# A change to a kernel

A Trainium2 kernel in Tile for eight cores. Each change is traced through the code before it is run; then its result is given, and at the end why.

## The inputs

From the reference program:

~~~python
kernel_name = 'mk_early_fusion_d1_tok_img768_r4_edd465'
~~~

The reference program's inputs, by name, type and shape, before any split over the cores:

~~~text
x: bfloat16 [32, 112, 112, 3]
txt: bfloat16 [32, 32, 192]
L0_tok_gamma: bfloat16 [3840]
L0_tok_beta: bfloat16 [3840]
L0_tok_W: bfloat16 [3840, 192]
L0_tok_b: bfloat16 [192]
L0_attn_w_qkv: bfloat16 [576, 192]
L0_attn_w_proj: bfloat16 [192, 192]
L0_attn_b_proj: bfloat16 [192]
L0_ffn_ln1_g: bfloat16 [192]
L0_ffn_ln1_b: bfloat16 [192]
L0_ffn_qkv_w: bfloat16 [576, 192]
L0_ffn_proj_w: bfloat16 [192, 192]
L0_ffn_proj_b: bfloat16 [192]
L0_ffn_ln2_g: bfloat16 [192]
L0_ffn_ln2_b: bfloat16 [192]
L0_ffn_gate_w: bfloat16 [8, 192]
L0_ffn_gate_b: bfloat16 [8]
L0_ffn_w1: bfloat16 [8, 768, 192]
L0_ffn_b1: bfloat16 [8, 768]
L0_ffn_w2: bfloat16 [8, 192, 768]
L0_ffn_b2: bfloat16 [8, 192]
~~~

## The kernel

This version passes the check below.

~~~python
import concourse.bass as bass
import concourse.tile as tile
from concourse import mybir
F32 = mybir.dt.float32
BF = mybir.dt.bfloat16
HF = mybir.dt.float16
ALU = mybir.AluOpType
ACT = mybir.ActivationFunctionType
AX = mybir.AxisListType
PSUM = bass.MemoryType.PSUM
GROUPS = [list(range(8))]
NT = 108
def input_shard_spec():
    s8 = ("core_a", "core_b", "hbm")
    return {
        "x": (s8, None, None, None),
        "txt": (s8, None, None),
        "L0_ffn_w1": (s8, None, None),
        "L0_ffn_w2": (s8, None, None),
    }
def dram_ap(t, offset, dims):
    base = t[tuple(slice(None) for _ in t.shape)]
    return bass.AP(tensor=base.tensor, offset=base.offset + offset, ap=[list(d) for d in dims])
def kernel(tc, ins, outs):
    nc = tc.nc
    out = outs[0]
    with tc.tile_pool(name="sb", bufs=1) as sb, \
         tc.tile_pool(name="wk", bufs=2) as wk:
        cur = {}
        def psum(**sizes):
            for k_ in reversed(list(cur)):
                cur.pop(k_)[0].__exit__(None, None, None)
            for k_, (n_, b_) in sizes.items():
                g_ = tc.tile_pool(name=f"ps_{k_}", bufs=b_, space=PSUM, reuse_waits="tile")
                cur[k_] = (g_, g_.__enter__(), n_)
        def pt_(k_, dt):
            _, pool, n_ = cur[k_]
            w_ = 512 if dt == F32 else 1024
            return pool.tile([128, w_] if n_ == 1 else [128, n_, w_], dt, name=f"t_{k_}", tag=k_)
        def big(dt=F32):
            return pt_("big", dt)
        def one(dt=F32):
            return pt_("one", dt)
        psum(tp=(1, 3), wp=(1, 3), one=(1, 2))
        xc = sb.tile([28, 7, 16, 48], BF, name="xc")
        xlr = sb.tile([28, 7, 2, 16, 3], BF, name="xlr")
        E = sb.tile([128, 384], BF, name="E")
        gam, bet = ins["L0_tok_gamma"], ins["L0_tok_beta"]
        gb = sb.tile([128, 2, 2, 15], BF, name="gb")
        wt = sb.tile([128, 2, 2880], BF, name="wt")
        wr = sb.tile([112, 2, 192], BF, name="wr")
        gr = sb.tile([112, 2], BF, name="gr")
        tokT = sb.tile([128, 8, 256], BF, name="tokT")
        tv = tokT[:].rearrange("p t (b c) -> p t b c", b=4)
        ones = sb.tile([128, 128], BF, name="ones")
        epst = sb.tile([128, 2], F32, name="epst")
        x = ins["x"]
        W = ins["L0_tok_W"]
        RW = 2880
        SORD = (3, 4, 0, 1, 2)
        EV = mybir.EngineType
        man = tc.manual_schedule()
        man.__enter__()
        def load_x(eng, w):
            eng.dma_start(out=xc[:, w, :, :], in_=dram_ap(x, 48 * w, [[16 * 336, 28], [336, 16], [1, 48]]))
        def load_w(eng, s):
            eng.dma_start(out=wt[:, :, s * 576:s * 576 + 576], in_=dram_ap(W, s * 576, [[RW, 128], [128 * RW, 2], [1, 576]]))
        nc.vector.memset(E[:], 0.0)
        nc.sync.dma_start(out=gb[:, :, 0, :], in_=dram_ap(gam, 0, [[15, 128], [1920, 2], [1, 15]]))
        nc.gpsimd.affine_select(out=E[:, 128:256], in_=E[:, 128:256], compare_op=ALU.not_equal, fill=1.0,
                                base=0, pattern=[[-1, 128]], channel_multiplier=1)
        for w, eng in enumerate((nc.sync, nc.scalar, nc.sync, nc.scalar, nc.sync, nc.scalar, nc.sync)):
            load_x(eng, w)
        nc.gpsimd.memset(wr[:, 1, :], 0.0)
        nc.gpsimd.memset(gr[:], 0.0)
        nc.gpsimd.memset(tv[:, :, :, 49:64], 0.0)
        nc.gpsimd.memset(tokT[:, 7, :], 0.0)
        for s in SORD:
            load_w(nc.gpsimd, s)
        nc.sync.dma_start(out=gb[:, :, 1, :], in_=dram_ap(bet, 0, [[15, 128], [1920, 2], [1, 15]]))
        ring = [(0, 0, 3, 240), (0, 48, 231, 240), (1, 0, 9, 15), (1, 64, 3612, 15)]
        for n, (a, p0, off, st) in enumerate(ring):
            nc.gpsimd.dma_start(out=gr[p0:p0 + 48, a:a + 1], in_=dram_ap(gam, off, [[st, 16], [1, 3], [1, 1]]))
            nc.sync.dma_start(out=wr[p0:p0 + 48, a, :], in_=dram_ap(W, off * 192, [[st * 192, 16], [192, 3], [1, 192]]))
        h = sb.tile([81, 4, 192], F32, name="h")
        nc.gpsimd.dma_start(out=h[49:81, :, :], in_=ins["txt"][:, :, :].rearrange("b t d -> t b d"))
        bt = sb.tile([1, 192], BF, name="bt")
        def row(v):
            return v[:].rearrange("(o d) -> o d", o=1)
        nc.gpsimd.dma_start(out=bt[:], in_=row(ins["L0_tok_b"]))
        wnat = [sb.tile([96, 8, 192], BF, name=f"wnat{a}") for a in range(2)]
        wvp = [sb.tile([97, 2, 384], HF, name=f"wvp{a}") for a in range(2)]
        wqk = [sb.tile([97, 2, 24, 32], HF, name=f"wqk{a}") for a in range(2)]
        pb = sb.tile([97, 2, 192], BF, name="pb")
        def load_wnat(a):
            qn, pn = (("L0_attn_w_qkv", "L0_attn_w_proj"), ("L0_ffn_qkv_w", "L0_ffn_proj_w"))[a]
            nc.sync.dma_start(out=wnat[a][:, 0:6, :], in_=ins[qn][:, :].rearrange("(i p) c -> p i c", p=96))
            nc.sync.dma_start(out=wnat[a][:, 6:8, :], in_=ins[pn][:, :].rearrange("(i p) c -> p i c", p=96))
        load_wnat(0)
        w1n = sb.tile([128, 6, 192], BF, name="w1n")
        nc.sync.dma_start(out=w1n[:], in_=ins["L0_ffn_w1"][0, :, :].rearrange("(i p) c -> p i c", p=128))
        w2n = sb.tile([96, 2, 768], BF, name="w2n")
        nc.sync.dma_start(out=w2n[:], in_=ins["L0_ffn_w2"][0, :, :].rearrange("(i p) c -> p i c", p=96))
        load_wnat(1)
        for a, n in enumerate(("L0_attn_b_proj", "L0_ffn_proj_b")):
            nc.gpsimd.dma_start(out=pb[96:97, a, :], in_=row(ins[n]))
        vec = sb.tile([12, 192], BF, name="vec")
        for i, n in enumerate(("L0_ffn_ln1_g", "L0_ffn_ln1_b", "L0_ffn_ln2_g", "L0_ffn_ln2_b")):
            nc.sync.dma_start(out=vec[i:i + 1, :], in_=row(ins[n]))
        nc.sync.dma_start(out=vec[4:12, :], in_=ins["L0_ffn_gate_w"][:, :])
        b1n = sb.tile([48, 128], BF, name="b1n")
        nc.sync.dma_start(out=b1n[:], in_=ins["L0_ffn_b1"][:, :].rearrange("e (i p) -> (e i) p", p=128))
        gtb = sb.tile([1, 8], BF, name="gtb")
        nc.sync.dma_start(out=gtb[:], in_=row(ins["L0_ffn_gate_b"]))
        b2s = sb.tile([8, 192], BF, name="b2s")
        nc.sync.dma_start(out=b2s[:], in_=ins["L0_ffn_b2"][:, :])
        ident = E[:, 128:256]
        def sh(d):
            return E[:, 128 + d:256 + d]
        nc.vector.memset(ones[:], 1.0)
        nc.vector.memset(epst[:, 0:1], 1e-3)
        nc.vector.memset(epst[:, 1:2], 1e-5)
        nc.vector.memset(xlr[:, 0, 0, :, :], 0.0)
        nc.vector.memset(xlr[:, 6, 1, :, :], 0.0)
        nc.scalar.preload_act_table_set("natural_log_exp_and_others")
        shr = sb.tile([128, 2, 128], BF, name="shr")
        nc.vector.tensor_copy(shr[:, 0, :], sh(1))
        nc.vector.memset(shr[:, 0, 15:128:16], 0.0)
        nc.vector.tensor_copy(shr[:, 1, :], sh(-1))
        nc.vector.memset(shr[:, 1, 0:128:16], 0.0)
        ih = sb.tile([128, 128], HF, name="ih")
        nc.vector.tensor_copy(ih[:], ident)
        q32 = sb.tile([128, 2], F32, name="q32")
        q32b = sb.tile([128, 2], BF, name="q32b")
        for u in range(2):
            nc.vector.tensor_reduce(out=q32[:, u:u + 1], in_=ident[:, u:128:32], axis=AX.X, op=ALU.add)
        nc.vector.tensor_copy(q32b[:], q32[:])
        gbf = sb.tile([128, 2, 15], F32, name="gbf")
        nc.vector.tensor_copy(gbf[:], gb[:, :, 0, :])
        warm = pt_("wp", F32)
        def dummy(k):
            for _ in range(k):
                nc.tensor.matmul(warm[:, 0:384], lhsT=E[:, 0:128], rhs=E[:], start=True, stop=True)
        dummy(2)
        ml_ps = one()
        for j in range(2):
            mm = [ident, shr[:, 0, :], shr[:, 1, :], sh(16), sh(-16), (sh(-112), sh(112))[j]]
            for n, m in enumerate(mm):
                nc.tensor.matmul(ml_ps[:, j:j + 1], lhsT=m, rhs=ones[:, 0:1], start=(n == 0), stop=(n == len(mm) - 1))
        dummy(8)
        mlr = sb.tile([128, 3], BF, name="mlr")
        nc.gpsimd.memset(mlr[:, 2:3], 1.0)
        D = sb.tile([128, 30, 128], HF, name="D")
        Dw = sb.tile([128, 6, 256], HF, name="Dw")
        wide = {}
        tps = [pt_("tp", BF) for _ in range(3)]
        tp2 = tps[2]
        KP = [128] * 6 + [96, 112]
        xcf = xc[:].rearrange("p w r f -> p w (r f)")
        xlf = xlr[:].rearrange("p w a r f -> p w (a r f)")
        tk = tv[:, :, :, 0:49].rearrange("p t b (k w) -> p t b k w", k=7)
        sqT = sb.tile([128, 8, 256], BF, name="sqT")
        def tsrc(P0, P1, t):
            return tps[t // 3][P0:P1, (t % 3) * 196:(t % 3) * 196 + 196].rearrange("p (w b k) -> p b k w", w=7, b=4)
        def tpo(P, t, w):
            return tps[t // 3][0:P, (t % 3) * 196 + w * 28:(t % 3) * 196 + w * 28 + 28]
        def build(n, s, j, c):
            g = gbf[:, j, s * 3 + c:s * 3 + c + 1]
            if (s, j) == (3, 1):
                o, src = Dw[:, c, :], E[:, 16:272]
                wide[(s, j, c)] = (Dw[:, c, 128:256], Dw[:, c, 0:128])
            elif (s, j) == (4, 0):
                o, src = Dw[:, 3 + c, :], E[:, 112:368]
                wide[(s, j, c)] = (Dw[:, 3 + c, 0:128], Dw[:, 3 + c, 128:256])
            else:
                o = D[:, n, :]
                src = (ident, shr[:, 0, :], shr[:, 1, :], sh(16), sh(-16))[s]
                wide[(s, j, c)] = (o, None)
            if n % 3 == 2:
                nc.scalar.activation(out=o, in_=src, func=ACT.Copy, scale=g)
            else:
                nc.vector.tensor_scalar(o, src, g, None, op0=ALU.mult)
        border = [(s, j, c) for s in SORD for j in range(2) for c in range(3)]
        for n in range(0, 21):
            build(n, *border[n])
        nc.vector.tensor_copy(mlr[:, 0:2], ml_ps[:, 0:2])
        nc.vector.tensor_copy(xlr[:, 1:7, 0, :, :], xc[:, 0:6, :, 45:48])
        nc.vector.tensor_copy(xlr[:, 0:6, 1, :, :], xc[:, 1:7, :, 0:3])
        for w in range(7):
            for t in range(6):
                o0 = (t // 3) * 384 + t % 3
                nc.tensor.transpose(tpo(128, t, w), xcf[:, w, o0:o0 + 382:3], ident[0:28, 0:28])
            dummy(2)
        for w in range(7):
            nc.tensor.transpose(tpo(96, 6, w), xlf[:, w, :], ident[0:28, 0:28])
        for w in range(7):
            nc.tensor.transpose(tpo(48, 7, w), xc[:, w, 15, :], ident[0:28, 0:28])
            nc.tensor.transpose(tp2[64:112, 196 + w * 28:224 + w * 28], xc[:, w, 0, :], ident[0:28, 0:28])
        for t in (0, 1, 2):
            nc.vector.tensor_copy(tk[:, t], tsrc(0, 128, t))
        for t in (3, 4, 5):
            nc.scalar.copy(tk[:, t], tsrc(0, 128, t))
        nc.vector.tensor_copy(tk[0:96, 6], tsrc(0, 96, 6))
        nc.vector.tensor_copy(tk[0:48, 7, :, 1:7, :], tsrc(0, 48, 7)[:, :, 0:6, :])
        nc.vector.tensor_copy(tk[64:112, 7, :, 0:6, :], tsrc(64, 112, 7)[:, :, 1:7, :])
        for n in range(21, 30):
            build(n, *border[n])
        nc.scalar.activation(out=sqT[:, 0:3, :], in_=tokT[:, 0:3, :], func=ACT.Square)
        nc.vector.tensor_tensor(out=sqT[:, 3:6, :], in0=tokT[:, 3:6, :], in1=tokT[:, 3:6, :], op=ALU.mult)
        nc.vector.tensor_tensor(out=sqT[0:96, 6, :], in0=tokT[0:96, 6, :], in1=tokT[0:96, 6, :], op=ALU.mult)
        nc.vector.tensor_tensor(out=sqT[0:112, 7, :], in0=tokT[0:112, 7, :], in1=tokT[0:112, 7, :], op=ALU.mult)
        weff = sb.tile([128, 8, 192], HF, name="weff")
        wp = [pt_("wp", F32) for _ in range(3)]
        def wchunk(s, j, c):
            return wt[:, j, s * 576 + c * 192:s * 576 + c * 192 + 192]
        def wpo(j, c):
            t = 3 * j + c
            return wp[t // 2][:, (t % 2) * 192:(t % 2) * 192 + 192]
        grf = sb.tile([112, 2], F32, name="grf")
        nc.gpsimd.tensor_copy(grf[:], gr[:])
        nc.gpsimd.tensor_scalar(weff[0:96, 6, :], wr[0:96, 0, :], grf[0:96, 0:1], None, op0=ALU.mult)
        nc.gpsimd.tensor_scalar(weff[0:112, 7, :], wr[:, 1, :], grf[:, 1:2], None, op0=ALU.mult)
        bw_ps = one()
        cnt = [0]
        def fold(s):
            for j in range(2):
                for c in range(3):
                    m, mx = wide[(s, j, c)]
                    t = 3 * j + c
                    nc.tensor.matmul(wpo(j, c), lhsT=m, rhs=wchunk(s, j, c), start=(s == SORD[0] and t % 2 == 0), stop=(s == SORD[4] and t % 2 == 1))
                    if mx is not None:
                        pend.append((j, c, s, mx))
            if s == SORD[1]:
                for j, c, s_, mx in pend:
                    nc.tensor.matmul(wpo(1 - j, c), lhsT=mx, rhs=wchunk(s_, j, c), start=False, stop=False)
        def bgsum(s):
            if s == SORD[0]:
                nc.tensor.matmul(bw_ps[:, 0:192], lhsT=E[:, 0:128], rhs=wchunk(s, 0, 0), start=True, stop=False)
            for j in range(2):
                for c in range(3):
                    g = cnt[0] % 4
                    cnt[0] += 1
                    nc.tensor.matmul(bw_ps[32 * g:32 * g + 2, 0:192], lhsT=gb[:, j, :, s * 3 + c], rhs=wchunk(s, j, c), start=False, stop=(cnt[0] > 26 and g > 0))
        pend = []
        fold(SORD[0])
        fold(SORD[1])
        bgsum(SORD[0])
        bgsum(SORD[1])
        st_ps = one()
        stv = st_ps[:, 0:4].rearrange("p (i u) -> p i u", i=2)
        fold(SORD[2])
        for i in range(2):
            for u, src in enumerate((tokT, sqT)):
                for t in range(8):
                    nc.tensor.matmul(stv[:, i, u:u + 1], lhsT=src[0:KP[t], t, 128 * i:128 * i + 128], rhs=mlr[0:KP[t], t // 3:t // 3 + 1],
                                     start=(t == 0), stop=(t == 7))
        fold(SORD[3])
        bgsum(SORD[2])
        bgsum(SORD[3])
        fold(SORD[4])
        def rstd(o, v, eps):
            nc.scalar.activation(out=o, in_=v, func=ACT.Ln, bias=eps, scale=1.0)
            return nc.scalar.activation(out=o, in_=o, func=ACT.Exp, scale=-0.5)
        m2 = sb.tile([128, 2, 2], F32, name="m2")
        nc.vector.tensor_scalar(m2[:], stv, 1.0 / 3840, None, op0=ALU.mult)
        pst = sb.tile([128, 4, 2], F32, name="pst")
        nc.vector.tensor_tensor(out=pst[:, 0, :], in0=m2[:, :, 0], in1=m2[:, :, 0], op=ALU.mult)
        nc.vector.tensor_tensor(out=pst[:, 1, :], in0=m2[:, :, 1], in1=pst[:, 0, :], op=ALU.subtract)
        rstd(pst[:, 2, :], pst[:, 1, :], epst[:, 0:1])
        nc.vector.scalar_tensor_tensor(out=pst[:, 3, :], in0=m2[:, :, 0], scalar=-1.0, in1=pst[:, 2, :], op0=ALU.mult, op1=ALU.mult)
        for b in range(3):
            (nc.vector.tensor_copy, nc.scalar.copy, nc.vector.tensor_copy)[b](
                weff[:, 2 * b:2 * b + 2, :], wp[b][:, 0:384].rearrange("p (t d) -> p t d", t=2))
        bgsum(SORD[4])
        nc.tensor.matmul(bw_ps[0:2, 0:192], lhsT=E[0:1, 127:129], rhs=bt[:], start=False, stop=True)
        bw = sb.tile([128, 192], HF, name="bw")
        nc.scalar.copy(bw[:], bw_ps[:, 0:192])
        mps = []
        cw_ps = None
        cbs = sb.tile([128, 192], F32, name="cbs")
        q1 = sb.tile([128, 2, 192], F32, name="q1")
        for i in range(2):
            mp = pt_("tp", F32)
            for t in (6, 7, 0, 1, 2, 3, 4, 5):
                nc.tensor.matmul(mp[:, 0:192], lhsT=tokT[0:KP[t], t, 128 * i:128 * i + 128], rhs=weff[0:KP[t], t, :],
                                 start=(t == 6), stop=(t == 5))
            mps.append(mp)
            if i == 0:
                cw_ps = pt_("tp", F32)
                for u in range(2):
                    nc.tensor.matmul(cw_ps[:, u * 192:u * 192 + 192], lhsT=q32b[:, u:u + 1].to_broadcast([128, 128]), rhs=bw[:], start=True, stop=True)
                nc.scalar.copy(cbs[:], cw_ps[:, 192:384])
                for u in range(2):
                    nc.vector.scalar_tensor_tensor(out=q1[:, u, :], in0=cw_ps[:, 0:192], scalar=pst[:, 3, u:u + 1], in1=cbs[:], op0=ALU.mult, op1=ALU.add)
        for i in range(2):
            for q in range(2):
                r = slice(64 * q, 64 * q + 49)
                nc.vector.scalar_tensor_tensor(out=h[0:49, 2 * i + q, :], in0=mps[i][r, 0:192], scalar=pst[r, 2, i:i + 1], in1=q1[r, i, :],
                                               op0=ALU.mult, op1=ALU.add)
        for a in range(2):
            nc.gpsimd.memset(wqk[a][:], 0.0)
            nc.gpsimd.memset(wqk[a][96:97, 1, 12:24, 16:17], 1.0)
            nc.gpsimd.tensor_copy(wvp[a][96:97, 1, 192:384], pb[96:97, a, :])
        nm = [sb.tile([81, 6, 2, 2, 32], HF, name=f"nm{p}") for p in range(2)]
        for p in range(2):
            nc.gpsimd.memset(nm[p][:], 0.0)
        vaug = sb.tile([81, 4, 12, 17], HF, name="vaug")
        nc.gpsimd.memset(vaug[:], 1.0)
        zT = sb.tile([97, 2, 324], HF, name="zT")
        nc.gpsimd.memset(zT[96:97, :, :], 1.0)
        oT = sb.tile([97, 2, 324], HF, name="oT")
        nc.gpsimd.memset(oT[96:97, :, :], 1.0)
        def wtrans(a, kt, dst, eng):
            for i in range(8):
                nc.tensor.transpose(dst[:, i * 96:(i + 1) * 96], wnat[a][:, i, kt * 96:(kt + 1) * 96], ident[0:96, 0:96])
            eng(wqk[a][0:96, kt, :, 0:16], dst[:, 0:384].rearrange("p (n d) -> p n d", d=16))
            eng(wvp[a][0:96, kt, :], dst[:, 384:768])
        for kt in range(2):
            wtrans(0, kt, pt_("wp", BF)[0:96, 0:768], nc.scalar.copy)
        w1t = sb.tile([128, 1152], BF, name="w1t")
        w2t = sb.tile([128, 1152], BF, name="w2t")
        vT = sb.tile([128, 24], F32, name="vT")
        vTa = sb.tile([96, 24], F32, name="vTa")
        b1T = sb.tile([128, 48], F32, name="b1T")
        gw = sb.tile([128, 2, 8], HF, name="gw")
        w1a = sb.tile([128, 8, 1152], BF, name="w1a")
        w2a = sb.tile([128, 8, 1152], BF, name="w2a")
        def w1trans():
            t_ = one(BF)
            for i in range(6):
                nc.tensor.transpose(t_[:, i * 128:(i + 1) * 128], w1n[:, i, 0:128], ident)
            nc.scalar.copy(w1t[:, 0:768], t_[:, 0:768])
            t_ = one(BF)
            for i in range(6):
                r = 64 * (i % 2)
                nc.tensor.transpose(t_[r:r + 64, (i // 2) * 128:(i // 2) * 128 + 128], w1n[:, i, 128:192], ident)
            nc.scalar.copy(w1t[:, 768:1152], t_[:, 0:384])
        def w2trans(hf):
            t_ = one(BF)
            for i in range(3):
                for d in range(2):
                    nc.tensor.transpose(t_[:, i * 192 + d * 96:i * 192 + (d + 1) * 96],
                                        w2n[:, d, (3 * hf + i) * 128:(3 * hf + i + 1) * 128], ident[0:96, 0:96])
            nc.scalar.copy(w2t[:, 576 * hf:576 * hf + 576], t_[:, 0:576])
        def vtrans():
            vp = one(BF)
            nc.tensor.transpose(vp[:, 0:12], vec[:, 0:128], ident[0:12, 0:12])
            nc.tensor.transpose(vp[0:64, 12:24], vec[:, 128:192], ident[0:12, 0:12])
            nc.tensor.transpose(vp[64:128, 12:24], vec[:, 128:192], ident[0:12, 0:12])
            nc.tensor.transpose(vp[0:96, 24:36], vec[:, 0:96], ident[0:12, 0:12])
            nc.tensor.transpose(vp[0:96, 36:48], vec[:, 96:192], ident[0:12, 0:12])
            nc.tensor.transpose(vp[:, 48:96], b1n[:], ident[0:48, 0:48])
            nc.vector.tensor_copy(vT[:], vp[:, 0:24])
            nc.vector.tensor_copy(vTa[:], vp[0:96, 24:48])
            nc.vector.tensor_copy(b1T[:], vp[:, 48:96])
            nc.vector.tensor_copy(gw[:], vT[:].rearrange("p (u n) -> p u n", u=2)[:, :, 4:12])
        def bcast():
            with tc.collective(replica_groups=GROUPS, shared_outs=[w1a[:], w2a[:]], sems=2) as cc:
                i1 = cc.remote_dma_broadcast_einops(w1a[:], w1t[:], remote_sem=cc.sems[0], repeat="R p f -> S p R f")
                i2 = cc.remote_dma_broadcast_einops(w2a[:], w2t[:], remote_sem=cc.sems[1], repeat="R p f -> S p R f")
                cc.wait_inc(cc.sems[0], i1, acquire=[w1a[:]])
                cc.wait_inc(cc.sems[1], i2, acquire=[w2a[:]])
        psum(S=(2, 2), one=(1, 4))
        h2 = sb.tile([81, 4, 192], F32, name="h2")
        z = sb.tile([81, 4, 192], F32, name="z")
        x2 = sb.tile([81, 4, 192], F32, name="x2")
        acc = sb.tile([81, 4, 192], F32, name="acc")
        accf = sb.tile([NT, 3, 192], F32, name="accf")
        tT = sb.tile([128, 2, 324], HF, name="tT")
        lastx = [None]
        def stats(src, p, nm_):
            mv = sb.tile([81, 2, 2], F32, name=f"mv{nm_}{p}")
            rs = sb.tile([81, 2], F32, name=f"rs{nm_}{p}")
            for q in range(2):
                bs = wk.tile([81, 6], F32, name="bs")
                nc.vector.bn_stats(out=bs[:], in_=src[:, 2 * p + q, :])
                nc.vector.bn_aggr(out=mv[:, q, :], in_=bs[:])
            lastx[0] = rstd(rs[:], mv[:, :, 1], epst[0:81, 1:2])
            return mv, rs
        def attention(a, p, zb, res, dst, g=None, bb=None):
            ps = slice(p * 162, p * 162 + 162)
            zp = one(HF)
            zv = zp[0:96, 0:328].rearrange("p (k n) -> p k n", k=2)
            for q in range(2):
                for kt in range(2):
                    nc.tensor.transpose(zv[:, kt, q * 82:q * 82 + 81], zb[:, q, kt * 96:(kt + 1) * 96], ih[0:81, 0:81])
            zvv = zv.rearrange("p k (q n) -> p k q n", q=2)[:, :, :, 0:81]
            dv = zT[0:96, :, ps].rearrange("p k (q n) -> p k q n", q=2)
            if g is None:
                nc.vector.tensor_copy(dv, zvv)
            else:
                for kt in range(2):
                    nc.vector.tensor_scalar(dv[:, kt], zvv[:, kt], g[kt], bb[kt], op0=ALU.mult, op1=ALU.add)
            yield
            qk = [sb.tile([128, 6, 81], HF, name=f"qk{a}{i}{p}") for i in range(2)]
            for i in (1, 0):
                pq = one()
                for t in range(6):
                    for kt in range(2):
                        K = 96 + kt
                        for q in range(2):
                            nc.tensor.matmul(pq[64 * q:64 * q + 64, t * 81:t * 81 + 81],
                                             lhsT=wqk[a][0:K, kt, i * 12 + 2 * t:i * 12 + 2 * t + 2, :].rearrange("p g d -> p (g d)"),
                                             rhs=zT[0:K, kt, p * 162 + q * 81:p * 162 + q * 81 + 81], start=(kt == 0), stop=(kt == 1))
                nc.scalar.copy(qk[i][:], pq[:, 0:486].rearrange("p (t n) -> p t n", t=6))
            yield
            pv = one()
            for q in range(2):
                for kt in range(2):
                    nc.tensor.matmul(pv[0:81, q * 192:q * 192 + 192], lhsT=zT[0:96, kt, p * 162 + q * 81:p * 162 + q * 81 + 81],
                                     rhs=wvp[a][0:96, kt, 0:192], start=(kt == 0), stop=(kt == 1))
            nc.scalar.copy(vaug[:, 2 * p:2 * p + 2, :, 0:16], pv[0:81, 0:384].rearrange("p (q h d) -> p q h d", q=2, h=12))
            osb = sb.tile([81, 2, 192], HF, name=f"osb{a}{p}")
            yield
            for q in range(2):
                S = pt_("S", F32)
                Sv = S[0:81, :, 0:486]
                for t in range(6):
                    for g_ in range(2):
                        r = slice(64 * q + 32 * g_, 64 * q + 32 * g_ + 32)
                        nc.tensor.matmul(Sv[:, g_, t * 81:t * 81 + 81], lhsT=qk[0][r, t, :], rhs=qk[1][r, t, :], start=True, stop=True)
                nc.vector.tensor_reduce(out=nm[p][:, :, q, :, 16].rearrange("p t g -> p g t"), in_=Sv.rearrange("p g (t n) -> p g t n", t=6),
                                        axis=AX.X, op=ALU.max, negate=True)
                yield
            np_ = one(HF)
            npv = np_[:, 0:492].rearrange("p (t n) -> p t n", t=6)[:, :, 0:81]
            for t in range(6):
                nc.tensor.transpose(npv[:, t, :], nm[p][:, t, :, :, :].rearrange("p q g d -> p (q g d)"), ih[0:81, 0:81])
            qa = wk.tile([128, 6, 81], HF, name="qa")
            nc.vector.tensor_tensor(out=qa[:], in0=qk[0][:], in1=npv, op=ALU.add)
            yield
            pts = []
            for q in range(2):
                ST = pt_("S", F32)
                STv = ST[0:81, :, 0:486]
                for t in range(6):
                    for g_ in range(2):
                        r = slice(64 * q + 32 * g_, 64 * q + 32 * g_ + 32)
                        nc.tensor.matmul(STv[:, g_, t * 81:t * 81 + 81], lhsT=qk[1][r, t, :], rhs=qa[r, t, :], start=True, stop=True)
                pt = wk.tile([81, 2, 486], HF, name="pt", bufs=4)
                nc.scalar.activation(out=pt[:], in_=STv, func=ACT.Exp, scale=0.25)
                pts.append(pt)
                yield
            O = one()
            Ov = O[0:81, 0:408].rearrange("p (q h d) -> p q h d", q=2, h=12)
            for q in range(2):
                for hh in range(12):
                    t, g_ = hh // 2, hh % 2
                    nc.tensor.matmul(Ov[:, q, hh, :], lhsT=pts[q][:, g_, t * 81:t * 81 + 81], rhs=vaug[:, 2 * p + q, hh, :], start=True, stop=True)
            rc = wk.tile([81, 2, 12, 1], F32, name="rc")
            nc.vector.reciprocal(rc[:], Ov[:, :, :, 16:17])
            nc.vector.tensor_tensor(out=osb[:].rearrange("p q (h d) -> p q h d", h=12), in0=Ov[:, :, :, 0:16],
                                    in1=rc[:].to_broadcast([81, 2, 12, 16]), op=ALU.mult)
            yield
            op = one(HF)
            ov = op[0:96, 0:328].rearrange("p (k n) -> p k n", k=2)
            for q in range(2):
                for kt in range(2):
                    nc.tensor.transpose(ov[:, kt, q * 82:q * 82 + 81], osb[:, q, kt * 96:(kt + 1) * 96], ih[0:81, 0:81])
            nc.scalar.copy(oT[0:96, :, ps].rearrange("p k (q n) -> p k q n", q=2), ov.rearrange("p k (q n) -> p k q n", q=2)[:, :, :, 0:81])
            yield
            pp = one()
            for q in range(2):
                for kt in range(2):
                    K = 96 + kt
                    nc.tensor.matmul(pp[0:81, q * 192:q * 192 + 192], lhsT=oT[0:K, kt, p * 162 + q * 81:p * 162 + q * 81 + 81],
                                     rhs=wvp[a][0:K, kt, 192:384], start=(kt == 0), stop=(kt == 1))
            nc.vector.tensor_tensor(out=dst[:, 2 * p:2 * p + 2, :], in0=pp[0:81, 0:384].rearrange("p (q d) -> p q d", q=2), in1=res[:, 2 * p:2 * p + 2, :], op=ALU.add)
            yield
        def wtrans1():
            for kt in range(2):
                t_ = one(BF)
                wtrans(1, kt, t_[0:96, 0:768], nc.scalar.copy)
        def pair(p):
            bs_ = slice(2 * p, 2 * p + 2)
            mv, rs = stats(h, p, "a")
            zb = sb.tile([81, 2, 192], HF, name=f"zb{p}")
            for q in range(2):
                nc.vector.tensor_scalar(zb[:, q, :], h[:, 2 * p + q, :], mv[:, q, 0:1], rs[:, q:q + 1], op0=ALU.subtract, op1=ALU.mult)
            yield
            yield from attention(0, p, zb, h, h2)
            mv, rs = stats(h2, p, "b")
            v1 = sb.tile([81, 3, 2], F32, name=f"v1{p}")
            nc.vector.tensor_tensor(out=v1[:, 0, :], in0=rs[:], in1=rs[:], op=ALU.mult)
            nc.vector.tensor_tensor(out=v1[:, 0, :], in0=v1[:, 0, :], in1=mv[:, :, 1], op=ALU.mult)
            rstd(v1[:, 1, :], v1[:, 0, :], epst[0:81, 1:2])
            nc.vector.tensor_tensor(out=v1[:, 2, :], in0=v1[:, 1, :], in1=rs[:], op=ALU.mult)
            z2 = sb.tile([81, 2, 192], HF, name=f"z2{p}")
            for q in range(2):
                nc.vector.tensor_scalar(z2[:, q, :], h2[:, 2 * p + q, :], mv[:, q, 0:1], v1[:, 2, q:q + 1], op0=ALU.subtract, op1=ALU.mult)
                nc.gpsimd.tensor_scalar(z[:, 2 * p + q, :], h2[:, 2 * p + q, :], mv[:, q, 0:1], rs[:, q:q + 1], op0=ALU.subtract, op1=ALU.mult)
            yield
            yield from attention(1, p, z2, z, x2, [vTa[:, 12 * k:12 * k + 1] for k in range(2)], [vTa[:, 12 * k + 1:12 * k + 2] for k in range(2)])
            mv, rs = stats(x2, p, "c")
            tb = sb.tile([81, 2, 256], HF, name=f"tb{p}")
            for q in range(2):
                nc.vector.tensor_scalar(tb[:, q, 0:192], x2[:, 2 * p + q, :], mv[:, q, 0:1], rs[:, q:q + 1], op0=ALU.subtract, op1=ALU.mult)
                nc.vector.tensor_copy(tb[:, q, 192:256], tb[:, q, 128:192])
            nc.gpsimd.tensor_tensor(out=acc[:, bs_, :], in0=h2[:, bs_, :], in1=x2[:, bs_, :], op=ALU.add)
            yield
            tq = one(HF)
            tqv = tq[:, 0:328].rearrange("p (u n) -> p u n", u=2)
            for q in range(2):
                for u in range(2):
                    nc.tensor.transpose(tqv[:, u, q * 82:q * 82 + 81], tb[:, q, u * 128:u * 128 + 128], ih[0:81, 0:81])
            for u in range(2):
                nc.vector.tensor_scalar(tT[:, u, p * 162:p * 162 + 162].rearrange("p (q n) -> p q n", q=2),
                                        tqv.rearrange("p u (q n) -> p u q n", q=2)[:, u, :, 0:81],
                                        vT[:, 12 * u + 2:12 * u + 3], vT[:, 12 * u + 3:12 * u + 4], op0=ALU.mult, op1=ALU.add)
            yield
        gA, gB = pair(0), pair(1)
        def step(g_):
            try:
                next(g_)
                return True
            except StopIteration:
                return False
        extra = {"w1": w1trans, "w2": lambda: w2trans(0), "w3": lambda: w2trans(1), "bc": bcast, "vt": vtrans, "wt": wtrans1}
        seq = ("A A B A A A B B A B w1 A A A w2 w3 bc vt B A B A A wt B B B A A "
               "B A B A B A A B B A B B A A B A B A A B A B A B B B B B B")
        for tok_ in seq.split():
            if tok_ in extra:
                extra[tok_]()
            else:
                assert step(gA if tok_ == "A" else gB), tok_
        assert not step(gA) and not step(gB)
        for i, (b, t0, t1, p0) in enumerate(((0, 0, 81, 0), (1, 0, 27, 81), (1, 27, 81, 108), (2, 0, 54, 162), (2, 54, 81, 216), (3, 0, 81, 243))):
            nc.sync.dma_start(out=accf[p0 % NT:p0 % NT + t1 - t0, p0 // NT, :], in_=acc[t0:t1, b, :])
        lg = one()
        for i in range(3):
            ts_ = slice(i * NT, i * NT + NT)
            o = lg[0:NT, i * 8:i * 8 + 8]
            nc.tensor.matmul(o, lhsT=tT[:, 0, ts_], rhs=gw[:, 0, :], start=True, stop=False)
            nc.tensor.matmul(o, lhsT=tT[0:64, 1, ts_], rhs=gw[0:64, 1, :], start=False, stop=False)
            nc.tensor.matmul(o, lhsT=ones[0:1, 0:NT], rhs=gtb[:], start=False, stop=True)
        L = sb.tile([NT, 3, 8], F32, name="L")
        m8 = sb.tile([NT, 3, 8], F32, name="m8")
        pr = sb.tile([NT, 3, 3], F32, name="pr")
        mk = sb.tile([NT, 3, 8], F32, name="mk")
        cw = sb.tile([NT, 3, 8], F32, name="cw")
        nc.scalar.preload_act_table_set("gelu_and_others")
        nc.vector.tensor_copy(L[:], lg[0:NT, 0:24].rearrange("p (i e) -> p i e", i=3))
        for i in range(3):
            nc.vector.max(out=m8[:, i, :], in_=L[:, i, :])
        nc.vector.tensor_tensor(out=pr[:, 0, :], in0=m8[:, :, 0], in1=m8[:, :, 1], op=ALU.subtract)
        nc.scalar.activation(out=pr[:, 1, :], in_=pr[:, 0, :], func=ACT.Tanh, scale=0.5)
        nc.vector.tensor_scalar(pr[:, 2, :], pr[:, 1, :], -0.5, 0.5, op0=ALU.mult, op1=ALU.add)
        nc.vector.tensor_tensor(out=mk[:], in0=L[:], in1=m8[:, :, 1:2].to_broadcast([NT, 3, 8]), op=ALU.is_ge)
        nc.vector.tensor_tensor(out=cw[:], in0=L[:], in1=m8[:, :, 0:1].to_broadcast([NT, 3, 8]), op=ALU.is_ge)
        prv = pr[:].rearrange("p k (i o) -> p k i o", o=1)
        nc.vector.tensor_tensor(out=mk[:], in0=mk[:], in1=prv[:, 2].to_broadcast([NT, 3, 8]), op=ALU.mult)
        nc.vector.tensor_tensor(out=cw[:], in0=cw[:], in1=prv[:, 1].to_broadcast([NT, 3, 8]), op=ALU.mult)
        nc.vector.tensor_tensor(out=cw[:], in0=cw[:], in1=mk[:], op=ALU.add)
        cwh = sb.tile([NT, 3, 8], HF, name="cwh")
        nc.vector.tensor_copy(cwh[:], cw[:])
        ob = sb.tile([NT, 576], BF, name="ob")
        psum(hp=(2, 3), one=(1, 2))
        w2v = w2a[:].rearrange("p e (i d) -> p e i d", i=6)
        hts = {}
        def w1_stage(e):
            ht = wk.tile([128, 6, 324], HF, name="ht")
            hps = [pt_("hp", F32) for _ in range(3)]
            for i in range(6):
                nc.tensor.matmul(hps[i // 2][:, i % 2, 0:324], lhsT=w1a[:, e, i * 128:(i + 1) * 128], rhs=tT[:, 0, :], start=True, stop=False)
            for i in range(6):
                r = slice(64 * (i % 2), 64 * (i % 2) + 64)
                nc.tensor.matmul(hps[i // 2][:, i % 2, 0:324], lhsT=w1a[r, e, 768 + (i // 2) * 128:768 + (i // 2) * 128 + 128],
                                 rhs=tT[r, 1, :], start=False, stop=True)
            for i in range(6):
                nc.scalar.activation(out=ht[:, i, :], in_=hps[i // 2][:, i % 2, 0:324], func=ACT.Gelu, bias=b1T[:, e * 6 + i:e * 6 + i + 1])
            hts[e] = ht
        def b2_stage():
            ct = one(HF)
            for i in range(3):
                nc.tensor.transpose(ct[0:8, i * NT:i * NT + NT], cwh[:, i, :], ih[0:NT, 0:NT])
            cT = sb.tile([8, 324], HF, name="cT")
            nc.vector.tensor_copy(cT[:], ct[0:8, 0:324])
            for i in range(3):
                bp = one()
                nc.tensor.matmul(bp[0:NT, 0:192], lhsT=cT[:, i * NT:i * NT + NT], rhs=b2s[:], start=True, stop=True)
                nc.vector.tensor_tensor(out=accf[:, i, :], in0=bp[0:NT, 0:192], in1=accf[:, i, :], op=ALU.add)
        def w2_stage(e):
            ht = hts.pop(e)
            for i in range(3):
                y = one()
                for k_ in range(6):
                    nc.tensor.matmul(y[0:NT, 0:192], lhsT=ht[:, k_, i * NT:i * NT + NT], rhs=w2v[:, e, k_, :], start=(k_ == 0), stop=(k_ == 5))
                dst = accf[:, i, :] if e < 7 else ob[:, i * 192:(i + 1) * 192]
                nc.vector.scalar_tensor_tensor(out=dst, in0=y[0:NT, 0:192], scalar=cw[:, i, e:e + 1], in1=accf[:, i, :], op0=ALU.mult, op1=ALU.add)
        if True:
            w1_stage(0)
            b2_stage()
            for e in range(8):
                if e < 7:
                    w1_stage(e + 1)
                w2_stage(e)
        man.__exit__(None, None, None)
        og = sb.tile([NT, 8, 576], BF, name="og")
        with tc.collective(replica_groups=GROUPS, shared_outs=[og[:]], sems=1) as cc:
            i1 = cc.remote_dma_broadcast_einops(og[:], ob[:], remote_sem=cc.sems[0], repeat="R p f -> S p R f")
            cc.wait_inc(cc.sems[0], i1, acquire=[og[:]])
        ov = out[:, :, :].rearrange("b t d -> (b t) d").rearrange("(r n) d -> n r d", r=8)
        for i in range(3):
            (nc.sync, nc.scalar, nc.sync)[i].dma_start(out=ov[i * NT:i * NT + NT, :, :], in_=og[:, :, i * 192:i * 192 + 192])
        psum()
~~~

## The check

Each version is built for the chip and then run in the instruction-level simulator with its race detector on. The run must end, and the outputs must be finite and agree with the reference within bounds. A version can fail by a data race, a semaphore race, a deadlock, NaN or inf, wrong values, a read of memory that it has not written, or a refusal by the build. The simulator fills memory that was never written with NaN and refuses most reads of bytes that still belong to an earlier tile. Tile gives a tile its slot at its first write; tiles of one tag take their slots in the order in which the code first writes them, while other ready work may be reordered; a deadlock over slots is found when the kernel is built.

## Change 1, to the kernel above

~~~diff
--- before.py
+++ after.py
@@ -360,6 +360,7 @@
                 i2 = cc.remote_dma_broadcast_einops(w2a[:], w2t[:], remote_sem=cc.sems[1], repeat="R p f -> S p R f")
                 cc.wait_inc(cc.sems[0], i1, acquire=[w1a[:]])
                 cc.wait_inc(cc.sems[1], i2, acquire=[w2a[:]])
+        man.__exit__(None, None, None)
         psum(S=(2, 2), one=(1, 4))
         h2 = sb.tile([81, 4, 192], F32, name="h2")
         z = sb.tile([81, 4, 192], F32, name="z")
@@ -516,8 +517,7 @@
             except StopIteration:
                 return False
         extra = {"w1": w1trans, "w2": lambda: w2trans(0), "w3": lambda: w2trans(1), "bc": bcast, "vt": vtrans, "wt": wtrans1}
-        seq = ("A A B A A A B B A B w1 A A A w2 w3 bc vt B A B A A wt B B B A A "
-               "B A B A B A A B B A B B A A B A B A A B A B A B B B B B B")
+        seq = "A " * 9 + "vt w1 w2 w3 bc " + "A " * 3 + "wt " + "A " * 14 + "B " * 26
         for tok_ in seq.split():
             if tok_ in extra:
                 extra[tok_]()
@@ -538,7 +538,8 @@
         pr = sb.tile([NT, 3, 3], F32, name="pr")
         mk = sb.tile([NT, 3, 8], F32, name="mk")
         cw = sb.tile([NT, 3, 8], F32, name="cw")
-        nc.scalar.preload_act_table_set("gelu_and_others")
+        with tc.issue_after(lastx[0].ins):
+            nc.scalar.preload_act_table_set("gelu_and_others")
         nc.vector.tensor_copy(L[:], lg[0:NT, 0:24].rearrange("p (i e) -> p i e", i=3))
         for i in range(3):
             nc.vector.max(out=m8[:, i, :], in_=L[:, i, :])
@@ -553,6 +554,8 @@
         nc.vector.tensor_tensor(out=cw[:], in0=cw[:], in1=mk[:], op=ALU.add)
         cwh = sb.tile([NT, 3, 8], HF, name="cwh")
         nc.vector.tensor_copy(cwh[:], cw[:])
+        man = tc.manual_schedule(engines={EV.PE, EV.Activation})
+        man.__enter__()
         ob = sb.tile([NT, 576], BF, name="ob")
         psum(hp=(2, 3), one=(1, 2))
         w2v = w2a[:].rearrange("p e (i d) -> p e i d", i=6)
~~~

### Trace

1. The hunks in order.
   - Hunk 1: `man.__exit__` before `psum(S=(2, 2), one=(1, 4))`, so the attention, router and weight broadcast leave the manual order.
   - Hunk 2: a new `seq`, which moves the first writes of tags `S`, `one`, `bs`, `qa`, `pt`, `rc` and the `w1 w2 w3 bc vt wt` calls.
   - Hunk 3: the gelu table preload sits under `tc.issue_after(lastx[0].ins)`.
   - Hunk 4: a second manual section for PE and Activation, opened before `psum(hp=(2, 3), one=(1, 2))`.

2. Names. `EV = mybir.EngineType` is set early. `lastx = [None]` is filled by `lastx[0] = rstd(...)`, and `rstd` returns its second activation, so `.ins` is taken from an instruction. By that point six `stats` calls have run, so it is not None. The later `man.__exit__` closes the new `man`; each section is entered and left once.

3. Generator counts. `attention` yields after zT, qk, pv, two score halves, qa, two exp halves, O, oT and pp: 11. `pair` yields 1 + 11 + 1 + 11 + 1 + 1 = 26. The new `seq` has 9 + 3 + 14 = 26 A and 26 B. The closing `assert not step(gA) and not step(gB)` therefore resumes both past their last yield, and both end. The count agrees.

4. Are the helpers' results written before they are read? The second attention starts at A's step 14. Its zT affine reads `vTa`, written by `vt` after step 9. Step 15 reads `wqk[1]`, written by `wt` after step 12. `bc` follows `w1 w2 w3`, so all 1152 columns of `w1t` (768 + 384) and of `w2t` (576 + 576) are traced first. `gw`, `b1T` and `vT` come from `vt`. B comes later still. Every read has an earlier traced writer.

5. Slots in the attention part. `S` takes 2 × 2 banks and `one` 4 banks: 8 banks, exactly PSUM. Can first-write order form a cycle? A's tiles now all precede B's, and within A each `one` tile is evacuated by an operation that needs no later `one` tile: `pq` by `scalar.copy`, `np_` by the qa add, `O` by reciprocal and multiply, `pp` by the residual add. For `S`, the two score tiles free after `tensor_reduce`, then the two `ST` tiles after Exp. `pt` has 4 buffers with two live per attention. `w1`, `w2`, `w3`, `vt` and `wt` each copy out what they write. No tile waits on a later one; the cost is overlap of A and B only.

6. Accumulation under automatic order. In `pq`, six groups share a bank with `start=(kt == 0)`; the Trainium skill's PSUM page says a first matmul clears the bits of the whole bank in its quadrants. In the second attention zT is written per `kt`, so could t=1, kt=0 be lifted over t=0, kt=1? That would lose a partial sum. Tile tracks PSUM dependencies by bank and gives two TensorE accesses of one bank queue order, so the pair stays in code order. The same covers `lg` with its three groups. The residual doubt is how that order edge is formed, which the printed lines do not show.

7. Row tiles: score matmuls use `r` at 64q + 32g_. Within one `S`, g_ selects row tiles of different groups, and `Sv[:, g_, ...]` puts them in different banks. Each bank of one S sees one row tile; the next S is another tile. No row-tile conflict arises.

8. The table preload. An Exp could be placed after the gelu preload, as A and B are free to move. The edge holds the preload behind B's final rstd, which is at the end of B's chain. An earlier-traced Exp moved behind it would meet a table load, since the compiler puts a load before every activation that needs one, as the Trainium skill's ScalarE page states. That costs time, not values.

9. Expert part. `hp` takes 3 × 2 banks and `one` 2: 8. First trip: w1_stage(0) fills three `hp`, gelu empties them, w1_stage(1) reuses them. Middle: w1_stage(2) needs the `ht` slot of expert 0, whose readers in w2_stage(0) precede it on PE. Last: e=7 only runs w2. PE and Activation keep the traced order; Vector, now free, evacuates `y` and `bp`, and the chain through `accf` is ordered by tracked read and write dependencies. `w1a` and `w2a` are acquired by `cc.wait_inc`. This closes on those lines.

10. Broadcast outside manual order: each semaphore has its own `wait_inc`, and sources precede the send by dependency. SBUF allocations are unchanged.

11. No fault was found. The riskiest new freedom is reordering among accumulation groups in one bank, closed by bank-level queue order between TensorE instructions. The forecast is a pass.

Verdict before the run: it passes the check (chance of passing: 85 in 100).

### Result

The version passed the check.

## Why change 1 passed

A near version read memory that it had not written, or went out of bounds:

~~~text
concourse.bass_interp.WorkerFailure: Worker process crashed during simulation: 1 (exit code 1), 2 (exit code 1), 3 (exit code 1), 4 (exit code 1), 5 (exit code 1), 6 (exit code 1), 7 (exit code 1), 8 (exit code 1)
Worker 1 raised RuntimeError: Attempt to read data for sbuf tensor vTa_553 (id: 55) accessed memory that's uninitialized
(The other workers' errors are in this exception's `raised`, and on stderr.)
~~~

From that version to this one:

~~~diff
--- before.py
+++ after.py
@@ -518,5 +518,5 @@
                 return False
         extra = {"w1": w1trans, "w2": lambda: w2trans(0), "w3": lambda: w2trans(1), "bc": bcast, "vt": vtrans, "wt": wtrans1}
-        seq = "A " * 26 + "w1 w2 w3 bc vt wt " + "B " * 26
+        seq = "A " * 9 + "vt w1 w2 w3 bc " + "A " * 3 + "wt " + "A " * 14 + "B " * 26
         for tok_ in seq.split():
             if tok_ in extra:
~~~

What could most easily break is the place of `vt` and `wt` in the new `seq`. Tile takes dependencies from the order in which the code writes instructions, so a reader traced before its writer does not wait for that write.

One `pair` has 26 steps: 1 + 11 + 1 + 11 + 1 + 1. Step 14 begins the second attention and reads `vTa` as `g[kt]` and `bb[kt]`; step 15 reads `wqk[1]`. The line `"A " * 9 + "vt w1 w2 w3 bc " + "A " * 3 + "wt " + "A " * 14` puts `vt` after 9 A steps and `wt` after 12, so both writers are traced first. These are the counts of A steps before them in the kernel before the change too. B starts only after A's 26.

The near version differs in that line alone: `"A " * 26` precedes `vt`. Its A step 14 reads `vTa` with no earlier write, and the message names it: `sbuf tensor vTa_553 ... accessed memory that's uninitialized`. `wt` was late there as well: step 15 would read `wqk[1]` with only the values of its memsets, a second early read that the message does not reach. The deciding rule comes from the code's trace order and from the language's dependency tracking; the message agrees with it.

The trace in hindsight. The forecast was right. Step 4 decided it: "A's step 14. Its zT affine reads `vTa`, written by `vt` after step 9", and step 15 against `wt` after step 12. Step 3's count of 26 supports it.

Step 6 has one false count: "six groups share a bank". The `pq` loop has 6 values of `t` and 2 of `q`, so 12 groups lie in the bank, six on each half of the partitions. Its claim about how TensorE order is kept rested on builder behaviour that the printed lines do not show, as it said itself. The run settles that this schedule gave right values and that no slot deadlock was found. It settles nothing about the chip.

To carry over. When a change reorders the calls that interleave generators and helper steps in a Tile kernel, count the steps to each first read of a helper's result, and check that the helper is traced before it.
